# A change to a kernel

A Trainium2 kernel in raw Bass. Each change is traced through the code before it is run; then its result is given, and at the end why.

## The inputs

From the reference program:

~~~python
kernel_name = 'mk_gnn_preln_d2_gnn_r32_b66fb5'
~~~

The reference program's inputs, by name, type and shape:

~~~text
x: float32 [625, 256]
src: int32 [10625]
dst: int32 [10625]
edge_weight: float32 [10625]
L0_gnn_W0: float32 [512, 256]
L0_gnn_b0: float32 [256]
L0_gnn_W1: float32 [512, 256]
L0_gnn_b1: float32 [256]
L0_gnn_W2: float32 [512, 256]
L0_gnn_b2: float32 [256]
L0_gnn_Wf: float32 [1024, 256]
L0_gnn_bf: float32 [256]
L1_gnn_W: float32 [256, 256]
L1_gnn_bias: float32 [256]
L1_gnn_gamma: float32 [256]
L1_gnn_beta: float32 [256]
~~~

## The kernel

This version passes the check below. Parts that the changes do not touch are left out, as marked.

~~~python
from contextlib import ExitStack
import concourse.bass as bass
from concourse import mybir
F32 = mybir.dt.float32
F32R = mybir.dt.float32r
BF16 = mybir.dt.bfloat16
F16 = mybir.dt.float16
I32 = mybir.dt.int32
U8 = mybir.dt.uint8
ALU = mybir.AluOpType
ACT = mybir.ActivationFunctionType
AX = mybir.AxisListType
P = 128
NODES = 625
EDGES = 10625
D = 256
KF = D // P
LAYERS = 3
NB = 5
BLK = NODES // NB
EP = 125
TILES = EDGES // EP
PER = TILES // NB
NODES_E = NODES + 1
HALVES = ((0, 312), (312, NODES_E))
KINDS = 4
WINDOW = 28
MARGIN = 10
PRE = PER + 2
RING = 46
OH = (NB - 1) * BLK + P
SLOW = 5
STAGES = 5
LOW_AFTER = (44, 56, 74)
HEAD_AFTER = 60
EPS = 1e-5
SCALAR_TILES = (0, 6, 10)
assert EP * TILES == EDGES and PER * NB == TILES and BLK * NB == NODES
def window_base(t):
    c, j = divmod(t, PER)
    return BLK * c + 22 * (j // 3) + 7 * (j % 3) - MARGIN
def window_pieces(r):
    out = []
    for t in range(TILES):
        base = window_base(t)
        lo, hi = max(base, BLK * r), min(base + WINDOW, BLK * (r + 1))
        if lo < hi:
            out.append((t, lo - base, lo - BLK * r, hi - lo))
    return out
def last_block(t):
    return min((window_base(t) + WINDOW - 1) // BLK, NB - 1)
class Steps:
    def __init__(self, eng, sem):
        self.eng, self.sem, self.n = eng, sem, 0
    def add(self, ins):
        self.n += 1
        ins.then_inc(self.sem, 1)
        return self.n
    def wait(self, n=None):
        self.eng.wait_ge(self.sem, self.n if n is None else n)
class Groups:
    def __init__(self, filled, banks):
        self.filled, self.banks = filled, banks
        self.index, self.bank, self.read, self.earlier = {}, {}, {}, {}
        self.last = {b: None for b in range(len(banks))}
        self.turn = 0
    def plan(self, names, read, first, banks=None):
        for i, name in enumerate(names):
            b = banks[i] if banks and banks[i] is not None else self.spare[self.turn % len(self.spare)]
            self.turn += not banks or banks[i] is None
            self.index[name] = len(self.index)
            self.bank[name], self.read[name] = self.banks[b], (read, first + i)
            self.earlier[name], self.last[b] = self.last[b], name
    def wait_free(self, eng, name):
        if self.earlier[name] is not None:
            eng.wait_ge(*self.read[self.earlier[name]])
    def wait_filled(self, eng, name):
        eng.wait_ge(self.filled, self.index[name] + 1)
def gnn_kernel(nc, x, src, dst, edge_weight, W0, b0, W1, b1, W2, b2, Wf, bf, W4, b4, gamma, beta, out):
    with ExitStack() as ctx:
        def psum(name, shape, dt):
            return ctx.enter_context(nc.psum_tensor(name, shape, dt))
        def sem(name):
            return ctx.enter_context(nc.semaphore(name))
        arena_base = (nc.sbuf_base + 31) // 32 * 32
        arena_top = [0]
        def size(shape, dt):
            n = 1
            for s in shape[1:]:
                n *= s
            return (n * {F32: 4, F32R: 4, I32: 4, BF16: 2, F16: 2}[dt] + 31) // 32 * 32
        def sb(name, shape, dt):
            t = nc.alloc_sbuf_tensor_at(name, shape, dt, offset=arena_base + arena_top[0])
            arena_top[0] += size(shape, dt)
            return t
        def overlay(start, end, specs):
            made = []
            for name, shape, dt in specs:
                made.append(nc.alloc_sbuf_tensor_at(name, shape, dt, offset=arena_base + start))
                start += size(shape, dt)
            assert start <= end, (start, end)
            return made
        ident = sb("ident", [P, P], F32)
# ... lines 104 to 106 left out
        zeros_bf = sb("zeros_bf", [EP, P], BF16)
        base_id = sb("base_id", [EP, NB, 18], F32)
        flag = sb("flag", [1, 1], I32)
        edge_rows_i = sb("edge_rows_i", [TILES, 2, EP], I32)
        edge_rows = sb("edge_rows", [TILES, 3, EP], F32)
        edge_cols = sb("edge_cols", [EP, 3, TILES], F32)
        weight_rest = sb("weight_rest", [EP, 2, TILES], F32)
        weight_parts = sb("weight_parts", [EP, 3, TILES], BF16)
        parts_f = sb("parts_f", [EP, 3, TILES], F32)
# ... lines 116 to 124 left out
        x_in = sb("x_in", [BLK, NB, D], F32)
        bf_all = sb("bf_all", [BLK, D], F32)
        vec_rows = sb("vec_rows", [6 * KF, P], F32)
        vecs = sb("vecs", [P, 6 * KF], F32)
        stats = sb("stats", [P, NB, 6], F32)
        moments = sb("moments", [P, NB, 2], F32)
        rstd = sb("rstd", [P, NB], F32)
# ... lines 132 to 137 left out
        RAW = 3
        raw = [sb(f"raw{i}", [P, 2 * KF, D], F32) for i in range(RAW)]
        wd = [[sb(f"wd{l}_{s}", [P, KF, D], F32R) for s in ("hi", "lo")] for l in range(LAYERS)]
        wb = [[sb(f"wb{l}_{s}", [P, KF, D], F32R) for s in ("hi", "lo")] for l in range(LAYERS)]
        wf01 = [sb(f"wf01_{s}", [P, 2 * KF, D], F32R) for s in ("hi", "lo")]
# ... lines 143 to 166 left out
        fence = ctx.enter_context(nc.sbuf_tensor("arena", [P, arena_top[0] + 32], U8))
# ... lines 168 to 173 left out
        bias_loaded = sem("bias_loaded")
        raw_loaded = [sem(f"raw_loaded{i}") for i in range(RAW)]
        ident_ready = sem("ident_ready")
        constants_ready = sem("constants_ready")
        pool_steps = sem("pool_steps")
        vector_steps = sem("vector_steps")
        edge_rows_ready = sem("edge_rows_ready")
        edge_cols_ready = sem("edge_cols_ready")
        parts_ready = sem("parts_ready")
        window_ready = sem("window_ready")
        high_window_ready = sem("high_window_ready")
        weighted_windows_ready = sem("weighted_windows_ready")
# ... lines 186 to 196 left out
        variance_ready = sem("variance_ready")
        std_ready = sem("std_ready")
        norm_ready = sem("norm_ready")
        h0_ready = sem("h0_ready")
# ... lines 201 to 209 left out
        u_lo_ready = sem("u_lo_ready")
# ... lines 211 to 217 left out
        weights_t_lo = sem("weights_t_lo")
        vecs_ready = sem("vecs_ready")
        xb_ready = sem("xb_ready")
# ... lines 221 to 224 left out
        h4_lo_ready = sem("h4_lo_ready")
# ... lines 226 to 229 left out
        QUADS = [(f, h) for h in range(2) for f in range(KF)]
        AGG = [(f, h) for f in range(KF) for h in range(2)]
        ROWS = ((0, 4), (4, 5))
        TURNS = [[(r, s) for s in range(4)] for r in range(NB)] + [[(r, 4) for r in range(4)], [(4, 4)]]
        WT_EARLY = 7
        Y_GROUPS = [[(0, b) for b in range(4)], [(0, 4)], [(1, 0), (1, 1)], [(1, 2), (1, 3), (1, 4)]]
        groups = Groups(filled, bank)
        groups.spare = (5, 6, 7)
# ... lines 238 to 246 left out
        groups.spare, groups.turn = (4, 5, 6, 7), 0
# ... lines 248 to 252 left out
        for l in range(1, LAYERS):
            groups.plan([("u", l, b) for b in range(2)], u_lo_ready, NB * l + 1)
            if l == 1:
                groups.plan([("wt", i) for i in range(1, WT_EARLY)], weights_t_lo, 2)
            groups.plan([("u", l, b) for b in range(2, NB)], u_lo_ready, NB * l + 3)
            groups.plan([("own", l, q) for q in range(4)], own_ready, 4 * l + 1)
            groups.plan([("z", l, q) for q in range(4)], z_read, 4 * l + 1, banks=range(4))
            groups.plan([("head", l, b) for b in range(NB)], x1_added, NB * l + 1, banks=(0, 1, None, None, None))
        groups.plan([("head", LAYERS, b) for b in range(NB)], x1_added, NB * LAYERS + 1)
        groups.plan([("wt", i) for i in range(WT_EARLY, len(TURNS))], weights_t_lo, WT_EARLY + 1)
        groups.plan([("h4", b) for b in range(NB)], h4_lo_ready, 1, banks=(0, 1, 2, 3, None))
        groups.plan([("g", b) for b in range(NB)], u_lo_ready, NB * LAYERS + 1)
        groups.plan([("agg", q) for q in range(4)], y_ready, 1, banks=range(4))
        groups.plan([("y", i) for i in range(len(Y_GROUPS))], out_ready, 1)
# ... lines 267 to 274 left out
        def _(sp):
# ... lines 276 to 286 left out
            for i, pairs in enumerate(Y_GROUPS):
# ... lines 288 to 290 left out
                sp.dma_start(out[BLK * b:BLK * (b + n), P * f:P * (f + 1)].rearrange("(b p) d -> p b d", p=BLK),
                             x_in[:, b:b + n, P * f:P * (f + 1)]).then_inc(out_stored, 16)
            sp.wait_ge(out_stored, 16 * len(Y_GROUPS))
        @block.gpsimd
        def _(pool):
            step = Steps(pool, pool_steps)
            step.add(pool.memset(ident[:, :], 0.0))
            step.wait()
            pool.affine_select(out=ident[:, :], in_=ident[:, :], compare_op=ALU.not_equal, fill=1.0,
                               base=0, pattern=[[-1, P]], channel_multiplier=1).then_inc(ident_ready, 1)
            pool.iota(base_id[:, :, :].rearrange("p c (a b) -> p c a b", b=3),
                      [[BLK, NB], [22, 6], [7, 3]], base=-MARGIN, channel_multiplier=0,
                      allow_small_or_imprecise_dtypes=True).then_inc(constants_ready, 1)
            pool.iota(node_id[:, :], [[1, OH]], base=0, channel_multiplier=0,
                      allow_small_or_imprecise_dtypes=True).then_inc(constants_ready, 1)
            pool.memset(ones_f[:, :], 1.0)
            pool.memset(zeros_bf[:, :], 0.0)
            pool.memset(counts[:, :, NODES:NODES_E].bitcast(F32), 0.0)
            pool.memset(h0_hi[:, :, NODES:NODES_E].bitcast(F32), 0.0)
# ... lines 310 to 312 left out
            for k in range(3):
                step.add(pool.tensor_copy(weight_parts[:, k, :], w))
                step.wait()
                if k < 2:
                    step.add(pool.tensor_tensor(weight_rest[:, k, :], w, weight_parts[:, k, :], ALU.subtract))
                    step.wait()
                    w = weight_rest[:, k, :]
            def weighted_windows(c, first=1):
                pool.wait_ge(window_ready, c + 1)
                hot = dst_hot[:, PER * c:PER * (c + 1), :, :]
                for k in range(first, KINDS):
                    part = weight_parts[:, k - 1, PER * c:PER * (c + 1)].unsqueeze(2).to_broadcast([EP, PER, WINDOW])
                    ins = pool.tensor_tensor(hot[:, :, k, :], hot[:, :, 0, :], part, ALU.mult)
                ins.then_inc(weighted_windows_ready, 1)
            def difference(l):
                r = raw[l]
                pool.wait_ge(raw_loaded[l], 16)
                pool.tensor_tensor(r[:, 0:KF, :], r[:, 0:KF, :], r[:, KF:2 * KF, :], ALU.subtract).then_inc(w_diff, 1)
            def low_part(n_hi, lo, source, hi):
                pool.wait_ge(w_hi, n_hi)
                pool.tensor_tensor(lo, source, hi.bitcast(F32), ALU.subtract).then_inc(w_lo_pool, 1)
            def sum_weights(g):
                r, s = divmod(g, NB)
                pool.wait_ge(block_copied, g + 1)
                part = stage[:, g % STAGES, :, :]
                step.add(pool.tensor_tensor(part[:, 1, :], part[:, 1, :], part[:, 2, :], ALU.add))
                step.wait()
                pool.tensor_tensor(weights[:, s, BLK * r:BLK * (r + 1)], part[:, 0, :], part[:, 1, :],
                                   ALU.add).then_inc(weights_summed, 1)
            weighted_windows(0, first=2)
            low_part(1, wb[0][1][:, :, :], raw[0][:, KF:2 * KF, :], wb[0][0][:, :, :])
            difference(0)
            weighted_windows(1)
            low_part(2, wd[0][1][:, :, :], raw[0][:, 0:KF, :], wd[0][0][:, :, :])
            weighted_windows(2)
            difference(1)
            difference(2)
            pool.tensor_copy(parts_f[:, :, :], weight_parts[:, :, :]).then_inc(parts_ready, 1)
            for g in range(NB * NB):
                sum_weights(g)
                if g == 4:
                    weighted_windows(3)
                    pool.wait_ge(bias_loaded, 16)
                    pool.wait_ge(h0_ready, NB)
                    pool.tensor_tensor(x_in[:, :, :], x_in[:, :, :],
                                       bf_all[:, :].unsqueeze(1).to_broadcast([BLK, NB, D]), ALU.add).then_inc(xb_ready, 1)
                if g == 9:
                    weighted_windows(4)
            pool.wait_ge(block_built, NB * NB)
# ... lines 362 to 378 left out
        def _(dve):
            step = Steps(dve, vector_steps)
            dve.wait_ge(edges_loaded, 32)
            dve.tensor_copy(edge_rows[:, 0:2, :], edge_rows_i[:, :, :]).then_inc(edge_rows_ready, 1)
            stds = [0]
            def inverse_std(o, variance):
                stds[0] += 1
                dve.tensor_scalar(o, variance, EPS, None, ALU.add).then_inc(variance_ready, 1)
                dve.wait_ge(std_ready, stds[0])
                step.add(dve.reciprocal(o, o))
                step.wait()
            def moments_of(b):
                step.add(dve.bn_stats(stats[0:BLK, b, :], x_in[:, b, :]))
            def scale_shift(blocks, ready):
                for b in blocks:
                    step.wait(step.n - len(blocks) + 1 if b == blocks[0] else None)
                    last = dve.bn_aggr(moments[0:BLK, b, :], stats[0:BLK, b, :])
                step.add(last)
                step.wait()
                lo, hi = blocks[0], blocks[-1] + 1
                inverse_std(rstd[0:BLK, lo:hi], moments[0:BLK, lo:hi, 1])
                dve.scalar_tensor_tensor(out=shift[0:BLK, lo:hi], in0=moments[0:BLK, lo:hi, 0], scalar=-1.0,
                                         in1=rstd[0:BLK, lo:hi], op0=ALU.mult, op1=ALU.mult).then_inc(ready, 1)
            groups.wait_filled(dve, "edges")
            e3 = groups.bank["edges"][0:EP, 0:3 * TILES].rearrange("p (v t) -> p v t", v=3)
# ... lines 404 to 406 left out
            step.add(dve.tensor_tensor(rel[:, :, :], edge_cols[:, 1, :].rearrange("p (c j) -> p c j", c=NB),
                                       base_id[:, :, 0:PER], ALU.subtract))
            step.wait()
            dve.wait_ge(constants_ready, 3)
            def plain_window(c):
                hot = dst_hot[:, PER * c:PER * (c + 1), :, :]
                ids = node_id[:, 0:WINDOW].unsqueeze(1).to_broadcast([EP, PER, WINDOW])
                at = rel[:, c, :].unsqueeze(2).to_broadcast([EP, PER, WINDOW])
                dve.tensor_tensor(hot[:, :, 0, :], ids, at, ALU.is_equal).then_inc(window_ready, 1)
            def high_window(c):
                hot = dst_hot[:, PER * c:PER * (c + 1), :, :]
                dve.wait_ge(pool_steps, 2)
                dve.wait_ge(window_ready, c + 1)
                part = weight_parts[:, 0, PER * c:PER * (c + 1)].unsqueeze(2).to_broadcast([EP, PER, WINDOW])
                dve.tensor_tensor(hot[:, :, 1, :], hot[:, :, 0, :], part, ALU.mult).then_inc(high_window_ready, 1)
            def source_tile(t):
                if t not in SCALAR_TILES:
                    dve.tensor_scalar(src_hot[:, t % RING, :], node_id[:, :], edge_cols[:, 0, t:t + 1], None,
                                      ALU.is_equal).then_inc(src_hot_vector, 1)
# ... lines 426 to 446 left out
            def low_rows(name, b, n):
                dve.wait_ge(u_hi_ready, n)
                dve.tensor_tensor(u_lo[:, b, :], groups.bank[name][0:BLK, 0:D], u_hi[:, b, :].bitcast(F32),
                                  ALU.subtract).then_inc(u_lo_ready, 1)
# ... lines 451 to 468 left out
            def low_part(n_hi, lo, source, hi):
                dve.wait_ge(w_hi, n_hi)
                dve.tensor_tensor(lo, source, hi.bitcast(F32), ALU.subtract).then_inc(w_lo_vector, 1)
            def low_parts(i):
                if i == 0:
                    low_part(3, wf01[1][:, 0:KF, :], raw[0][:, 0:KF, :], wf01[0][:, 0:KF, :])
                if i in (1, 2):
                    low_part(2 * i + 2, wb[i][1][:, :, :], raw[i][:, KF:2 * KF, :], wb[i][0][:, :, :])
                    low_part(2 * i + 3, wd[i][1][:, :, :], raw[i][:, 0:KF, :], wd[i][0][:, :, :])
                if i == 2:
                    low_part(8, wf01[1][:, KF:2 * KF, :], raw[0][:, KF:2 * KF, :], wf01[0][:, KF:2 * KF, :])
            def count_columns(i):
                lo, hi = ROWS[i]
                groups.wait_filled(dve, ("cnt", i))
                c = groups.bank[("cnt", i)][0:BLK, 0:2 * (hi - lo)].rearrange("p (r two) -> p r two", two=2)[:, :, 0]
                step.add(dve.tensor_scalar(count_cols[:, 0, lo:hi], c, 1.0, None, ALU.max))
                step.wait()
                dve.reciprocal(count_cols[:, 0, lo:hi], count_cols[:, 0, lo:hi])
                dve.tensor_scalar(count_cols[:, 1, lo:hi], c, 1.0, None, ALU.min).then_inc(count_cols_ready, 1)
            def add_head(l, b):
                if l == 0 and b == 0:
                    dve.wait_ge(xb_ready, 1)
                groups.wait_filled(dve, ("head", l, b))
                dve.wait_ge(x1_added, NB * (l - 1) + b + 1) if l else None
                dve.tensor_tensor(x_in[:, b, :], x_in[:, b, :], groups.bank[("head", l, b)][0:BLK, 0:D],
                                  ALU.add).then_inc(x1_added, 1)
            dve.wait_ge(flag_ready, 1)
            general = dve.value_load(flag[0:1, 0:1], min_val=0, max_val=1)
            with dve.If(general > 0):
                dve.wait_ge(parts_ready, 1)
                for r in range(NB):
                    with dve.Fori(0, PER) as j:
                        for i in range(SLOW):
# ... lines 502 to 534 left out
            def turned(i, t):
                b, pairs = groups.bank[("wt", i)], TURNS[i]
                r, s = pairs[0]
                if len(pairs) == 1:
                    return b[0:BLK, 0:BLK], t[:, r, BLK * s:BLK * (s + 1)]
                if pairs[1][0] == r:
                    return b[0:BLK, 0:4 * BLK], t[:, r, BLK * s:BLK * (s + 4)]
                return b[0:BLK, 0:4 * BLK].rearrange("p (r n) -> p r n", r=4), t[:, r:r + 4, BLK * s:BLK * (s + 1)]
            def z_step(l, q):
                f, h = QUADS[q]
                a, e = HALVES[h]
                n = 4 * l + q + 1
                groups.wait_filled(dve, ("z", l, q))
                if l == 0 and f == 0:
                    dve.wait_ge(count_rows_ready, 1 if h == 0 else 3)
                    dve.wait_ge(constants_ready, 4)
                dve.tensor_tensor(pre_t[:, f, a:e], groups.bank[("z", l, q)][:, 0:e - a], inv_count[:, a:e],
                                  ALU.mult).then_inc(z_read, 1)
                dve.wait_ge(z_read, n)
                dve.wait_ge(own_masked, n)
                dve.tensor_tensor(pre_t[:, f, a:e], pre_t[:, f, a:e], own[:, f, a:e], ALU.add).then_inc(z_ready, 1)
            def h_low(l, q):
                f, h = QUADS[q]
                a, e = HALVES[h]
                dve.wait_ge(h_hi_ready, NB + 4 * l + q + 1)
                dve.scalar_tensor_tensor(out=h_lo[l + 1][:, f, a:e], in0=pre_t[:, f, a:e], scalar=0.0,
                                         in1=h_hi[l + 1][:, f, a:e].bitcast(F32), op0=ALU.max,
                                         op1=ALU.subtract).then_inc(h_lo_ready, 1)
            def turned_low(i):
                dve.wait_ge(weights_t_hi, i + 1)
                p, lo = turned(i, weights_lo)
                dve.tensor_tensor(lo, p, turned(i, weights_hi)[1].bitcast(F32), ALU.subtract).then_inc(weights_t_lo, 1)
            for l in range(LAYERS):
                if l >= 1:
# ... lines 569 to 571 left out
                                turned_low(i)
                        low_rows(("u", l, b), b, NB * l + b + 1)
                z_step(l, 0)
                z_step(l, 1)
                if l == 0:
                    count_columns(1)
                h_low(l, 0)
                h_low(l, 1)
                if l == 0:
                    turned_low(0)
# ... lines 582 to 588 left out
            for part in ((0, 1, 2), (3, 4)):
                for b in part:
                    add_head(LAYERS, b)
                for b in part:
                    dve.wait_ge(x1_added, NB * LAYERS + b + 1)
                    moments_of(b)
                scale_shift(part, norm4_ready)
            for b in range(NB):
                dve.wait_ge(h4_hi_ready, b + 1)
                t2 = groups.bank[("h4", b)][:, 0:KF * BLK].rearrange("p (f n) -> p f n", f=KF)
                cols = slice(BLK * b, BLK * (b + 1))
                dve.tensor_tensor(h4_lo[:, :, cols], t2, h4_hi[:, :, cols].bitcast(F32),
                                  ALU.subtract).then_inc(h4_lo_ready, 1)
            for b in range(NB):
                low_rows(("g", b), b, NB * LAYERS + b + 1)
            vec = lambda k, f: vecs[:, KF * k + f:KF * k + f + 1]
            for f in range(KF):
                for h, (a, e) in enumerate(HALVES):
                    q = AGG.index((f, h))
                    groups.wait_filled(dve, ("agg", q))
                    step.add(dve.bn_stats(stats[:, 2 * f + h, :], groups.bank[("agg", q)][:, 0:min(e, NODES) - a]))
                step.wait()
                step.add(dve.bn_aggr(moments[:, f, :], stats[:, 2 * f:2 * f + 2, :].rearrange("p a b -> p (a b)")))
                step.wait()
                stds[0] += 1
                dve.tensor_scalar(rstd[:, f:f + 1], moments[:, f, 1:2], EPS, None, ALU.add).then_inc(variance_ready, 1)
                step.add(dve.tensor_tensor(shift[:, f:f + 1], moments[:, f, 0:1], vec(3, f), ALU.add))
                step.wait()
                step.add(dve.tensor_tensor(shift[:, f:f + 1], vec(3, f), shift[:, f:f + 1], ALU.subtract))
                dve.wait_ge(std_ready, stds[0])
                step.add(dve.reciprocal(rstd[:, f:f + 1], rstd[:, f:f + 1]))
                step.wait()
                step.add(dve.tensor_tensor(rstd[:, f:f + 1], rstd[:, f:f + 1], vec(4, f), ALU.mult))
                step.wait()
                dve.scalar_tensor_tensor(out=shift[:, f:f + 1], in0=shift[:, f:f + 1], scalar=rstd[:, f:f + 1],
                                         in1=vec(5, f), op0=ALU.mult, op1=ALU.add).then_inc(bn_ready, 1)
            for i, pairs in enumerate(Y_GROUPS):
                f, b = pairs[0]
# ... lines 627 to 629 left out
                dve.tensor_tensor(o, o, groups.bank[("y", i)][0:BLK, 0:P * n].rearrange("p (b d) -> p b d", b=n),
                                  ALU.add).then_inc(out_ready, 1)
        @block.scalar
        def _(act):
            act.dma_start(edge_rows[:, 2, :], edge_weight.rearrange("(t p) -> t p", p=EP)).then_inc(edge_weights_loaded, 16)
            act.dma_start(x_in[:, :, :], x.rearrange("(b p) d -> p b d", p=BLK)).then_inc(x_loaded, 16)
            copy = lambda o, i: nc.scalar.activation(o, i, ACT.Copy)
            stds = [0]
            def root(o):
                stds[0] += 1
                act.wait_ge(variance_ready, stds[0])
                nc.scalar.activation(o, o, ACT.Sqrt).then_inc(std_ready, 1)
            def high_part(o, i):
                copy(o, i).then_inc(w_hi, 1)
            tiles_made = [0]
            def source_tile(t):
                if tiles_made[0]:
                    act.wait_ge(src_hot_scalar, tiles_made[0])
                tiles_made[0] += 1
                nc.scalar.activation(distance[:, :], node_id[:, :], ACT.Abs, bias=edge_cols[:, 0, t:t + 1],
                                     scale=-1.0).then_inc(distance_ready, 1)
                act.wait_ge(distance_ready, tiles_made[0])
                nc.scalar.activation(src_hot[:, t % RING, :], distance[:, :], ACT.Relu, bias=1.0,
                                     scale=-1.0).then_inc(src_hot_scalar, 1)
            def high_rows(name, b):
                groups.wait_filled(act, name)
                copy(u_hi[:, b, :], groups.bank[name][0:BLK, 0:D]).then_inc(u_hi_ready, 1)
            def own_terms(l):
                for q, (f, h) in enumerate(QUADS):
                    a, e = HALVES[h]
                    groups.wait_filled(act, ("own", l, q))
                    if l >= 1:
                        act.wait_ge(z_ready, 4 * (l - 1) + q + 1)
                    nc.scalar.activation(own[:, f, a:e], groups.bank[("own", l, q)][:, 0:e - a], ACT.Identity,
                                         bias=vecs[:, KF * l + f:KF * l + f + 1]).then_inc(own_ready, 1)
            act.wait_ge(edge_cols_ready, 1)
            act.wait_ge(constants_ready, 3)
            source_tile(0)
            act.wait_ge(raw_loaded[0], 16)
            high_part(wb[0][0][:, :, :], raw[0][:, KF:2 * KF, :])
            root(rstd[0:BLK, 0:NB])
            act.wait_ge(norm_ready, 1)
            for b in range(NB):
                nc.scalar.activation(h0[:, b, :], x_in[:, b, :], ACT.Relu, bias=shift[0:BLK, b:b + 1],
                                     scale=rstd[0:BLK, b:b + 1]).then_inc(h0_ready, 1)
            for b in range(NB):
                if b == 3:
                    source_tile(6)
                groups.wait_filled(act, ("h0", b))
                t2 = groups.bank[("h0", b)][:, 0:KF * BLK].rearrange("p (f n) -> p f n", f=KF)
                copy(h0_hi[:, :, BLK * b:BLK * (b + 1)], t2).then_inc(h_hi_ready, 1)
            source_tile(10)
            high_rows(("u", 0, 0), 0)
            act.wait_ge(w_diff, 1)
            high_part(wd[0][0][:, :, :], raw[0][:, 0:KF, :])
            for b in range(1, NB):
                high_rows(("u", 0, b), b)
            act.wait_ge(vecs_ready, 1)
            def copy_block(g):
                r, s = divmod(g, NB)
                act.wait_ge(block_built, g + 1)
                if g >= STAGES:
                    act.wait_ge(weights_summed, g - STAGES + 1)
                copy(counts[:, s, BLK * r:BLK * (r + 1)], built[g % NB][0:BLK, 0, 0:BLK])
                copy(stage[:, g % STAGES, :, :], built[g % NB][0:BLK, 1:KINDS, 0:BLK]).then_inc(block_copied, 1)
            for r in range(NB):
                for s in range(NB):
                    copy_block(NB * r + s)
                if r == 0:
                    own_terms(0)
                    act.wait_ge(raw_loaded[0], 32)
                    high_part(wf01[0][:, 0:KF, :], raw[0][:, 0:KF, :])
                    act.wait_ge(w_diff, 3)
                if r in (1, 2):
                    high_part(wb[r][0][:, :, :], raw[r][:, KF:2 * KF, :])
# ... lines 705 to 707 left out
            def count_row(k, i):
                lo, hi = ROWS[i]
                groups.wait_filled(act, ("row", k, i))
                copy((inv_count, has_edge)[k][:, BLK * lo:BLK * hi],
                     groups.bank[("row", k, i)][:, 0:BLK * (hi - lo)]).then_inc(count_rows_ready, 1)
            count_row(0, 0)
            count_row(1, 0)
            act.wait_ge(raw_loaded[1], 32)
            high_part(wf23_hi[:, :, :], raw[1][:, :, :])
            def turned(i):
                b, pairs = groups.bank[("wt", i)], TURNS[i]
                r, s = pairs[0]
                if len(pairs) == 1:
                    return b[0:BLK, 0:BLK], weights_hi[:, r, BLK * s:BLK * (s + 1)]
                if pairs[1][0] == r:
                    return b[0:BLK, 0:4 * BLK], weights_hi[:, r, BLK * s:BLK * (s + 4)]
                return (b[0:BLK, 0:4 * BLK].rearrange("p (r n) -> p r n", r=4),
                        weights_hi[:, r:r + 4, BLK * s:BLK * (s + 1)])
            def turned_high(i):
                groups.wait_filled(act, ("wt", i))
                p, hi = turned(i)
                copy(hi, p).then_inc(weights_t_hi, 1)
            for l in range(LAYERS):
# ... lines 731 to 737 left out
                for q, (f, h) in enumerate(QUADS):
                    a, e = HALVES[h]
                    if l == 0 and q == 2:
                        turned_high(0)
                        count_row(0, 1)
                        count_row(1, 1)
                    act.wait_ge(z_ready, 4 * l + q + 1)
                    nc.scalar.activation(h_hi[l + 1][:, f, a:e], pre_t[:, f, a:e], ACT.Relu).then_inc(h_hi_ready, 1)
                if l == 0:
                    act.wait_ge(raw_loaded[2], 32)
                    high_part(w4[0][:, :, :], raw[2][:, 0:KF, :])
            act.wait_ge(h_lo_ready, 4 * LAYERS)
            n = 0
            for part in ((0, 1, 2), (3, 4)):
                root(rstd[0:BLK, part[0]:part[-1] + 1])
                n += 1
                act.wait_ge(norm4_ready, n)
                for b in part:
                    nc.scalar.activation(h4_rows[:, b, :], x_in[:, b, :], ACT.Relu, bias=shift[0:BLK, b:b + 1],
                                         scale=rstd[0:BLK, b:b + 1]).then_inc(h4_rows_ready, 1)
            for b in range(NB):
                groups.wait_filled(act, ("h4", b))
                t2 = groups.bank[("h4", b)][:, 0:KF * BLK].rearrange("p (f n) -> p f n", f=KF)
                copy(h4_hi[:, :, BLK * b:BLK * (b + 1)], t2).then_inc(h4_hi_ready, 1)
            for b in range(NB):
                high_rows(("g", b), b)
            for f in range(KF):
                root(rstd[:, f:f + 1])
                act.wait_ge(bn_ready, f + 1)
                for h, (a, e) in enumerate(HALVES):
                    e = min(e, NODES)
                    q = AGG.index((f, h))
                    nc.scalar.activation(pre_t[:, f, a:e], groups.bank[("agg", q)][:, 0:e - a], ACT.Relu,
                                         bias=shift[:, f:f + 1], scale=rstd[:, f:f + 1]).then_inc(y_ready, 1)
        @block.tensor
        def _(pe):
            def three(o, lhs, rhs, start, stop):
                (lh, ll), (rh, rl) = lhs, rhs
                pe.matmul(o, lh, rh, start=start, stop=False)
                pe.matmul(o, ll, rh, start=False, stop=False)
                return pe.matmul(o, lh, rl, start=False, stop=stop)
            def fill(name):
                groups.wait_free(pe, name)
                return groups.bank[name]
            pe.wait_ge(ident_ready, 1)
            pe.wait_ge(edge_rows_ready, 1)
            pe.wait_ge(edge_weights_loaded, 16)
# ... lines 785 to 792 left out
            def turn_h0(b):
                pe.wait_ge(h0_ready, b + 1)
                o = fill(("h0", b))
                for f in range(KF):
                    ins = pe.transpose(o[:, BLK * f:BLK * (f + 1)], h0[:, b, P * f:P * (f + 1)], ident[0:BLK, 0:BLK])
                ins.then_inc(filled, 1)
            def project(name, b, lhs, rhs):
                o = fill(name)
                for k in range(len(lhs)):
                    ins = three(o[0:BLK, 0:D], lhs[k], rhs[k], k == 0, k == len(lhs) - 1)
                ins.then_inc(filled, 1)
            def feature_rows(hi, lo, b):
                return [(hi[:, k, BLK * b:BLK * (b + 1)], lo[:, k, BLK * b:BLK * (b + 1)]) for k in range(KF)]
            def neighbour_terms(l, blocks=range(NB)):
                for b in blocks:
                    if l == 0:
                        pe.wait_ge(h0_lo_ready, b + 1)
                        pe.wait_ge(*LO_WB0)
                    elif b in (0, 2):
                        pe.wait_ge(h_lo_ready, 4 * (l - 1) + (2 if b == 0 else 4))
                    project(("u", l, b), b, feature_rows(h_hi[l], h_lo[l], b),
                            [(wb[l][0][:, k, :], wb[l][1][:, k, :]) for k in range(KF)])
            def own_terms(l):
                for q, (f, h) in enumerate(QUADS):
                    a, e = HALVES[h]
                    o = fill(("own", l, q))
                    fc = slice(P * f, P * (f + 1))
                    for k in range(KF):
                        ins = three(o[:, 0:e - a], (wd[l][0][:, k, fc], wd[l][1][:, k, fc]),
                                    (h_hi[l][:, k, a:e], h_lo[l][:, k, a:e]), k == 0, k == KF - 1)
                    ins.then_inc(filled, 1)
            def head(l):
                (wh, c), (wl, _) = wf_of(l, 0), wf_of(l, 1)
                for b in range(NB):
                    if l == LAYERS and b in (0, 2):
                        pe.wait_ge(h_lo_ready, 4 * (l - 1) + (2 if b == 0 else 4))
                    project(("head", l, b), b, feature_rows(h_hi[l], h_lo[l], b),
                            [(wh[:, c + k, :], wl[:, c + k, :]) for k in range(KF)])
            def edges_into(i, r, low):
                cols = groups.bank[("cnt", i)][0:BLK, 2 * (r - ROWS[i][0]):2 * (r - ROWS[i][0]) + 2]
                parts = [counts, counts_lo] if low else [counts]
                pe.wait_ge(block_copied, NB * (r + 1))
                for part in parts:
                    for s in range(NB):
                        ins = pe.matmul(cols, part[:, s, BLK * r:BLK * (r + 1)], ones_r[:, :],
                                        start=(s == 0 and part is counts), stop=(s == NB - 1 and part is parts[-1]),
                                        skip_group_check=True)
                return ins
            def count_rows(i):
                pe.wait_ge(count_cols_ready, i + 1)
                lo, hi = ROWS[i]
                for k in range(2):
                    o = fill(("row", k, i))
                    for b in range(lo, hi):
                        ins = pe.matmul(o[:, BLK * (b - lo):BLK * (b - lo + 1)],
                                        count_cols[:, k, b:b + 1].to_broadcast([BLK, P]), ident[0:BLK, 0:BLK],
                                        start=True, stop=True)
                    ins.then_inc(filled, 1)
            def first_counts(low):
                fill(("cnt", 0))
                for r in range(*ROWS[0]):
                    ins = edges_into(0, r, low)
                ins.then_inc(filled, 1)
# ... lines 856 to 861 left out
            def between(r):
                if r == 0:
                    pe.wait_ge(*LO_WD0)
                    own_terms(0)
                if r == 1:
                    pe.wait_ge(*LO_WF0)
                    head(0)
# ... lines 869 to 901 left out
                def wait_tile(t):
                    made[t in SCALAR_TILES] += 1
                    if t in SCALAR_TILES:
                        pe.wait_ge(src_hot_scalar, made[1])
                    else:
                        pe.wait_ge(src_hot_vector, made[0])
                    if t % PER == 0:
                        pe.wait_ge(high_window_ready, 1)
                        pe.wait_ge(weighted_windows_ready, t // PER + 1)
# ... lines 911 to 913 left out
                    def place(s, i):
                        t, c0, n0, n = pieces[i]
                        return pe.matmul(built[s][:, :, n0:n0 + n], src_hot[:, t % RING, BLK * s:BLK * s + P],
                                         dst_hot[:, t, :, c0:c0 + n], start=(i == 0), stop=(i == len(pieces) - 1),
                                         skip_group_check=True)
# ... lines 919 to 967 left out
            def turn_weights(indices):
                pe.wait_ge(weights_summed, NB * NB)
                for i in indices:
                    o = fill(("wt", i))
                    for n, (r, s) in enumerate(TURNS[i]):
                        ins = pe.transpose(o[0:BLK, BLK * n:BLK * (n + 1)], weights[:, s, BLK * r:BLK * (r + 1)],
                                           ident[0:BLK, 0:BLK])
                    ins.then_inc(filled, 1)
# ... lines 976 to 995 left out
                pe.wait_ge(*(LO_WF1 if l == 1 else LO_WF23))
                head(l)
            head(LAYERS)
            for b in range(NB):
                pe.wait_ge(h4_rows_ready, b + 1)
                o = fill(("h4", b))
                for f in range(KF):
                    ins = pe.transpose(o[:, BLK * f:BLK * (f + 1)], h4_rows[:, b, P * f:P * (f + 1)], ident[0:BLK, 0:BLK])
                ins.then_inc(filled, 1)
            pe.wait_ge(*LO_W4)
            for b in range(NB):
                pe.wait_ge(h4_lo_ready, b + 1)
                project(("g", b), b, feature_rows(h4_hi, h4_lo, b), [(w4[0][:, k, :], w4[1][:, k, :]) for k in range(KF)])
            pe.wait_ge(u_lo_ready, NB * (LAYERS + 1))
            for q, (f, h) in enumerate(AGG):
                a, e = HALVES[h]
                o = fill(("agg", q))
                for k in range(NB):
                    ins = three(o[:, 0:e - a], (u_hi[:, k, P * f:P * (f + 1)], u_lo[:, k, P * f:P * (f + 1)]),
                                (weights_hi[:, k, a:e], weights_lo[:, k, a:e]), k == 0, k == NB - 1)
                ins.then_inc(filled, 1)
            for i, pairs in enumerate(Y_GROUPS):
# ... lines 1018 to 1022 left out
_INS = ['x', 'src', 'dst', 'edge_weight', 'L0_gnn_W0', 'L0_gnn_b0', 'L0_gnn_W1', 'L0_gnn_b1', 'L0_gnn_W2', 'L0_gnn_b2',
        'L0_gnn_Wf', 'L0_gnn_bf', 'L1_gnn_W', 'L1_gnn_bias', 'L1_gnn_gamma', 'L1_gnn_beta']
def kernel(**inputs):
# ... lines 1026 to 1030 left out
    for name in _INS:
        a = _np.ascontiguousarray(inputs[name])
        arrays[f"in_{name}_dram"] = a
        args.append(nc.dram_tensor(f"in_{name}_dram", a.shape, mybir.dt.from_np(a.dtype), kind="ExternalInput").ap())
    args.append(nc.dram_tensor("out_dram", (NODES, D), F32, kind="ExternalOutput").ap())
# ... lines 1036 to 1038 left out
~~~

## The check

Each version is built for the chip and then run in the instruction-level simulator with its race detector on. The run must end, and the outputs must be finite and agree with the reference within bounds. A version can fail by a data race, a semaphore race, a deadlock, NaN or inf, wrong values, a read of memory that it has not written, or a refusal by the build. The simulator fills memory that was never written with NaN and refuses most reads of bytes that still belong to an earlier tile. The race detector takes semaphore waits and drains, with what follows from them, as order. Queue order serves between TensorE's matmuls and transposes, except in the row-tile case below; on another engine it does not order a compute instruction's write after an earlier compute instruction's read, whatever the distance. It also counts as data races, when nothing orders them, two engines on one PSUM bank and 32-partition quadrant, reads included; two matmuls from different row tiles of one tiling mode into one bank and quadrant; and two Pool instructions in which different Q7 cores both read or both write the same 16 partitions, the cores being counted from each operand's start partition. A wait on an engine's compute instruction covers its earlier compute instructions. Most reads of SBUF or PSUM bytes last written under another tensor's name are refused, padding included.

## Change 1, to the kernel above

~~~diff
--- before.py
+++ after.py
@@ -31,8 +31,8 @@
 OH = (NB - 1) * BLK + P
 SLOW = 5
 STAGES = 5
-LOW_AFTER = (44, 56, 74)
-HEAD_AFTER = 60
+LOW_AFTER = (33, 53, 74)
+HEAD_AFTER = 46
 EPS = 1e-5
 SCALAR_TILES = (0, 6, 10)
 assert EP * TILES == EDGES and PER * NB == TILES and BLK * NB == NODES
@@ -107,6 +107,8 @@
         zeros_bf = sb("zeros_bf", [EP, P], BF16)
         base_id = sb("base_id", [EP, NB, 18], F32)
         flag = sb("flag", [1, 1], I32)
+        eps = sb("eps", [P, 1], F32)
+        root_table = sb("root_table", [1, 1], F32)
         edge_rows_i = sb("edge_rows_i", [TILES, 2, EP], I32)
         edge_rows = sb("edge_rows", [TILES, 3, EP], F32)
         edge_cols = sb("edge_cols", [EP, 3, TILES], F32)
@@ -231,7 +233,7 @@
         AGG = [(f, h) for f in range(KF) for h in range(2)]
         ROWS = ((0, 4), (4, 5))
         TURNS = [[(r, s) for s in range(4)] for r in range(NB)] + [[(r, 4) for r in range(4)], [(4, 4)]]
-        WT_EARLY = 7
+        WT_EARLY = 4
         Y_GROUPS = [[(0, b) for b in range(4)], [(0, 4)], [(1, 0), (1, 1)], [(1, 2), (1, 3), (1, 4)]]
         groups = Groups(filled, bank)
         groups.spare = (5, 6, 7)
@@ -253,14 +255,16 @@
         for l in range(1, LAYERS):
             groups.plan([("u", l, b) for b in range(2)], u_lo_ready, NB * l + 1)
             if l == 1:
-                groups.plan([("wt", i) for i in range(1, WT_EARLY)], weights_t_lo, 2)
+                groups.plan([("wt", i) for i in range(1, WT_EARLY)], weights_t_lo, 2, banks=(0, 1, None, None, None, None))
             groups.plan([("u", l, b) for b in range(2, NB)], u_lo_ready, NB * l + 3)
             groups.plan([("own", l, q) for q in range(4)], own_ready, 4 * l + 1)
             groups.plan([("z", l, q) for q in range(4)], z_read, 4 * l + 1, banks=range(4))
             groups.plan([("head", l, b) for b in range(NB)], x1_added, NB * l + 1, banks=(0, 1, None, None, None))
         groups.plan([("head", LAYERS, b) for b in range(NB)], x1_added, NB * LAYERS + 1)
-        groups.plan([("wt", i) for i in range(WT_EARLY, len(TURNS))], weights_t_lo, WT_EARLY + 1)
-        groups.plan([("h4", b) for b in range(NB)], h4_lo_ready, 1, banks=(0, 1, 2, 3, None))
+        groups.plan([("wt", WT_EARLY)], weights_t_lo, WT_EARLY + 1)
+        groups.plan([("h4", b) for b in range(3)], h4_lo_ready, 1, banks=(0, 1, 2))
+        groups.plan([("wt", i) for i in range(WT_EARLY + 1, len(TURNS))], weights_t_lo, WT_EARLY + 2)
+        groups.plan([("h4", b) for b in (3, 4)], h4_lo_ready, 4, banks=(3, None))
         groups.plan([("g", b) for b in range(NB)], u_lo_ready, NB * LAYERS + 1)
         groups.plan([("agg", q) for q in range(4)], y_ready, 1, banks=range(4))
         groups.plan([("y", i) for i in range(len(Y_GROUPS))], out_ready, 1)
@@ -303,6 +307,7 @@
                       allow_small_or_imprecise_dtypes=True).then_inc(constants_ready, 1)
             pool.iota(node_id[:, :], [[1, OH]], base=0, channel_multiplier=0,
                       allow_small_or_imprecise_dtypes=True).then_inc(constants_ready, 1)
+            pool.memset(eps[:, :], EPS)
             pool.memset(ones_f[:, :], 1.0)
             pool.memset(zeros_bf[:, :], 0.0)
             pool.memset(counts[:, :, NODES:NODES_E].bitcast(F32), 0.0)
@@ -343,19 +348,19 @@
             low_part(1, wb[0][1][:, :, :], raw[0][:, KF:2 * KF, :], wb[0][0][:, :, :])
             difference(0)
             weighted_windows(1)
+            pool.wait_ge(bias_loaded, 16)
+            pool.wait_ge(h0_ready, NB)
+            pool.wait_ge(norm_ready, 1)
+            pool.tensor_tensor(x_in[:, :, :], x_in[:, :, :],
+                               bf_all[:, :].unsqueeze(1).to_broadcast([BLK, NB, D]), ALU.add).then_inc(xb_ready, 1)
             low_part(2, wd[0][1][:, :, :], raw[0][:, 0:KF, :], wd[0][0][:, :, :])
             weighted_windows(2)
             difference(1)
             difference(2)
-            pool.tensor_copy(parts_f[:, :, :], weight_parts[:, :, :]).then_inc(parts_ready, 1)
             for g in range(NB * NB):
                 sum_weights(g)
                 if g == 4:
                     weighted_windows(3)
-                    pool.wait_ge(bias_loaded, 16)
-                    pool.wait_ge(h0_ready, NB)
-                    pool.tensor_tensor(x_in[:, :, :], x_in[:, :, :],
-                                       bf_all[:, :].unsqueeze(1).to_broadcast([BLK, NB, D]), ALU.add).then_inc(xb_ready, 1)
                 if g == 9:
                     weighted_windows(4)
             pool.wait_ge(block_built, NB * NB)
@@ -381,22 +386,18 @@
             dve.wait_ge(edges_loaded, 32)
             dve.tensor_copy(edge_rows[:, 0:2, :], edge_rows_i[:, :, :]).then_inc(edge_rows_ready, 1)
             stds = [0]
-            def inverse_std(o, variance):
-                stds[0] += 1
-                dve.tensor_scalar(o, variance, EPS, None, ALU.add).then_inc(variance_ready, 1)
-                dve.wait_ge(std_ready, stds[0])
-                step.add(dve.reciprocal(o, o))
-                step.wait()
             def moments_of(b):
                 step.add(dve.bn_stats(stats[0:BLK, b, :], x_in[:, b, :]))
             def scale_shift(blocks, ready):
                 for b in blocks:
                     step.wait(step.n - len(blocks) + 1 if b == blocks[0] else None)
                     last = dve.bn_aggr(moments[0:BLK, b, :], stats[0:BLK, b, :])
-                step.add(last)
+                last.then_inc(variance_ready, 1)
+                stds[0] += 1
+                dve.wait_ge(std_ready, stds[0])
+                lo, hi = blocks[0], blocks[-1] + 1
+                step.add(dve.reciprocal(rstd[0:BLK, lo:hi], rstd[0:BLK, lo:hi]))
                 step.wait()
-                lo, hi = blocks[0], blocks[-1] + 1
-                inverse_std(rstd[0:BLK, lo:hi], moments[0:BLK, lo:hi, 1])
                 dve.scalar_tensor_tensor(out=shift[0:BLK, lo:hi], in0=moments[0:BLK, lo:hi, 0], scalar=-1.0,
                                          in1=rstd[0:BLK, lo:hi], op0=ALU.mult, op1=ALU.mult).then_inc(ready, 1)
             groups.wait_filled(dve, "edges")
@@ -495,6 +496,8 @@
             dve.wait_ge(flag_ready, 1)
             general = dve.value_load(flag[0:1, 0:1], min_val=0, max_val=1)
             with dve.If(general > 0):
+                dve.wait_ge(pool_steps, 6)
+                dve.tensor_copy(parts_f[:, :, :], weight_parts[:, :, :]).then_inc(parts_ready, 1)
                 dve.wait_ge(parts_ready, 1)
                 for r in range(NB):
                     with dve.Fori(0, PER) as j:
@@ -572,9 +575,9 @@
                                 turned_low(i)
                         low_rows(("u", l, b), b, NB * l + b + 1)
                 z_step(l, 0)
-                z_step(l, 1)
                 if l == 0:
                     count_columns(1)
+                z_step(l, 1)
                 h_low(l, 0)
                 h_low(l, 1)
                 if l == 0:
@@ -594,11 +597,15 @@
                     moments_of(b)
                 scale_shift(part, norm4_ready)
             for b in range(NB):
+                if b == 3:
+                    turned_low(WT_EARLY)
                 dve.wait_ge(h4_hi_ready, b + 1)
                 t2 = groups.bank[("h4", b)][:, 0:KF * BLK].rearrange("p (f n) -> p f n", f=KF)
                 cols = slice(BLK * b, BLK * (b + 1))
                 dve.tensor_tensor(h4_lo[:, :, cols], t2, h4_hi[:, :, cols].bitcast(F32),
                                   ALU.subtract).then_inc(h4_lo_ready, 1)
+            for i in range(WT_EARLY + 1, len(TURNS)):
+                turned_low(i)
             for b in range(NB):
                 low_rows(("g", b), b, NB * LAYERS + b + 1)
             vec = lambda k, f: vecs[:, KF * k + f:KF * k + f + 1]
@@ -608,10 +615,10 @@
                     groups.wait_filled(dve, ("agg", q))
                     step.add(dve.bn_stats(stats[:, 2 * f + h, :], groups.bank[("agg", q)][:, 0:min(e, NODES) - a]))
                 step.wait()
-                step.add(dve.bn_aggr(moments[:, f, :], stats[:, 2 * f:2 * f + 2, :].rearrange("p a b -> p (a b)")))
-                step.wait()
                 stds[0] += 1
-                dve.tensor_scalar(rstd[:, f:f + 1], moments[:, f, 1:2], EPS, None, ALU.add).then_inc(variance_ready, 1)
+                dve.bn_aggr(moments[:, f, :],
+                            stats[:, 2 * f:2 * f + 2, :].rearrange("p a b -> p (a b)")).then_inc(variance_ready, 1)
+                dve.wait_ge(variance_ready, stds[0])
                 step.add(dve.tensor_tensor(shift[:, f:f + 1], moments[:, f, 0:1], vec(3, f), ALU.add))
                 step.wait()
                 step.add(dve.tensor_tensor(shift[:, f:f + 1], vec(3, f), shift[:, f:f + 1], ALU.subtract))
@@ -635,10 +642,12 @@
             act.dma_start(x_in[:, :, :], x.rearrange("(b p) d -> p b d", p=BLK)).then_inc(x_loaded, 16)
             copy = lambda o, i: nc.scalar.activation(o, i, ACT.Copy)
             stds = [0]
-            def root(o):
+            act.wait_ge(ident_ready, 1)
+            nc.scalar.activation(root_table[:, :], ident[0:1, 0:1], ACT.Sqrt)
+            def root(o, variance):
                 stds[0] += 1
                 act.wait_ge(variance_ready, stds[0])
-                nc.scalar.activation(o, o, ACT.Sqrt).then_inc(std_ready, 1)
+                nc.scalar.activation(o, variance, ACT.Sqrt, bias=eps[0:o.shape[0], :]).then_inc(std_ready, 1)
             def high_part(o, i):
                 copy(o, i).then_inc(w_hi, 1)
             tiles_made = [0]
@@ -654,8 +663,9 @@
             def high_rows(name, b):
                 groups.wait_filled(act, name)
                 copy(u_hi[:, b, :], groups.bank[name][0:BLK, 0:D]).then_inc(u_hi_ready, 1)
-            def own_terms(l):
-                for q, (f, h) in enumerate(QUADS):
+            def own_terms(l, quads=range(4)):
+                for q in quads:
+                    f, h = QUADS[q]
                     a, e = HALVES[h]
                     groups.wait_filled(act, ("own", l, q))
                     if l >= 1:
@@ -667,7 +677,7 @@
             source_tile(0)
             act.wait_ge(raw_loaded[0], 16)
             high_part(wb[0][0][:, :, :], raw[0][:, KF:2 * KF, :])
-            root(rstd[0:BLK, 0:NB])
+            root(rstd[0:BLK, 0:NB], moments[0:BLK, 0:NB, 1])
             act.wait_ge(norm_ready, 1)
             for b in range(NB):
                 nc.scalar.activation(h0[:, b, :], x_in[:, b, :], ACT.Relu, bias=shift[0:BLK, b:b + 1],
@@ -695,8 +705,9 @@
             for r in range(NB):
                 for s in range(NB):
                     copy_block(NB * r + s)
+                    if r == 0 and s:
+                        own_terms(0, (s - 1,))
                 if r == 0:
-                    own_terms(0)
                     act.wait_ge(raw_loaded[0], 32)
                     high_part(wf01[0][:, 0:KF, :], raw[0][:, 0:KF, :])
                     act.wait_ge(w_diff, 3)
@@ -749,20 +760,24 @@
             act.wait_ge(h_lo_ready, 4 * LAYERS)
             n = 0
             for part in ((0, 1, 2), (3, 4)):
-                root(rstd[0:BLK, part[0]:part[-1] + 1])
+                root(rstd[0:BLK, part[0]:part[-1] + 1], moments[0:BLK, part[0]:part[-1] + 1, 1])
                 n += 1
                 act.wait_ge(norm4_ready, n)
                 for b in part:
                     nc.scalar.activation(h4_rows[:, b, :], x_in[:, b, :], ACT.Relu, bias=shift[0:BLK, b:b + 1],
                                          scale=rstd[0:BLK, b:b + 1]).then_inc(h4_rows_ready, 1)
             for b in range(NB):
+                if b == 3:
+                    turned_high(WT_EARLY)
                 groups.wait_filled(act, ("h4", b))
                 t2 = groups.bank[("h4", b)][:, 0:KF * BLK].rearrange("p (f n) -> p f n", f=KF)
                 copy(h4_hi[:, :, BLK * b:BLK * (b + 1)], t2).then_inc(h4_hi_ready, 1)
+            for i in range(WT_EARLY + 1, len(TURNS)):
+                turned_high(i)
             for b in range(NB):
                 high_rows(("g", b), b)
             for f in range(KF):
-                root(rstd[:, f:f + 1])
+                root(rstd[:, f:f + 1], moments[:, f, 1:2])
                 act.wait_ge(bn_ready, f + 1)
                 for h, (a, e) in enumerate(HALVES):
                     e = min(e, NODES)
@@ -996,7 +1011,10 @@
                 pe.wait_ge(*(LO_WF1 if l == 1 else LO_WF23))
                 head(l)
             head(LAYERS)
+            turn_weights((WT_EARLY,))
             for b in range(NB):
+                if b == 3:
+                    turn_weights(range(WT_EARLY + 1, len(TURNS)))
                 pe.wait_ge(h4_rows_ready, b + 1)
                 o = fill(("h4", b))
                 for f in range(KF):
@@ -1006,11 +1024,12 @@
             for b in range(NB):
                 pe.wait_ge(h4_lo_ready, b + 1)
                 project(("g", b), b, feature_rows(h4_hi, h4_lo, b), [(w4[0][:, k, :], w4[1][:, k, :]) for k in range(KF)])
-            pe.wait_ge(u_lo_ready, NB * (LAYERS + 1))
             for q, (f, h) in enumerate(AGG):
                 a, e = HALVES[h]
                 o = fill(("agg", q))
                 for k in range(NB):
+                    if q == 0:
+                        pe.wait_ge(u_lo_ready, NB * LAYERS + k + 1)
                     ins = three(o[:, 0:e - a], (u_hi[:, k, P * f:P * (f + 1)], u_lo[:, k, P * f:P * (f + 1)]),
                                 (weights_hi[:, k, a:e], weights_lo[:, k, a:e]), k == 0, k == NB - 1)
                 ins.then_inc(filled, 1)
~~~

### Trace

1. The hunks, in order:
- `LOW_AFTER` (44,56,74)→(33,53,74), `HEAD_AFTER` 60→46: Vector program positions.
- New SBUF `eps` [128,1] and `root_table` [1,1].
- `WT_EARLY` 7→4; `wt`, `h4` plans and banks.
- Pool: `eps` memset, bias add on `x_in` moved earlier, `parts_f` copy removed.
- Vector: epsilon add dropped, `variance_ready` now on `bn_aggr`; `parts_f` copied inside the `If`; `count_columns(1)` before `z_step(l, 1)`; late `turned_low`.
- Scalar: `Sqrt` warm-up, `root(o, variance)` with bias `eps`, `own_terms(0)` interleaved with copies, late `turned_high`.
- Tensor: late `turn_weights`, per-`k` `u_lo_ready` wait.

2. Who writes `eps` before the first root? `pool.memset(eps[:, :], EPS)` has no increment. It stands after the two iotas, which give `constants_ready` 1 and 2. Scalar waits for 3; the third increment is in lines left out. A second chain is printed: `high_window` on Vector waits `pool_steps` ≥ 2, and step 2 is the first `weight_parts` copy, after the memset. A Vector increment behind that wait carries it to Scalar. The call's place relative to the first `scale_shift` is left out. The bias is [125,1] for a [125,5] or [128,1] for a [128,1] operand, legal for ACTIVATE. `root_table` reads `ident[0:1, 0:1]` = 1.0 after `ident_ready`; nothing reads its output.

3. Statistics chain. `last.then_inc(variance_ready, 1)` covers the earlier `bn_aggr`s. `root` waits for 1, reads `moments`, writes `rstd`; Vector waits `std_ready` 1, then takes the reciprocal. Its later read of `moments` is ordered through that round trip, replacing the removed step wait. Both sides count 1, 2, 3, 4, 5 (all blocks, two parts, two features). In the last pair Vector waits `variance_ready` itself before reading `moments[:, f, 0:1]`.

4. Scalar writes `rstd`, which Scalar also read earlier. Is that an unordered write after read? The h0 reads increment `h0_ready`; Pool waits for 5 before `xb_ready`; Vector waits `xb_ready` in `add_head(0, 0)`; later `variance_ready` 2 and 3 carry it. For the last roots, the h4 reads give `h4_rows_ready`, PE waits for it, and `("agg", q)` filled brings it back to Vector and to `variance_ready` 4. The same path orders the overwrites of `moments` and `shift`.

5. Bias add. Vector's `bn_stats` reads of `x_in` are covered by `pool.wait_ge(norm_ready, 1)`, Scalar's by `h0_ready` ≥ 5. Could the early wait hang? Before h0, Scalar needs `ident_ready`, `edge_cols_ready`, `constants_ready`, its own `distance_ready`, `raw_loaded[0]`, `variance_ready` 1 and `norm_ready`; `w_diff` 1 comes after h0 there, and Pool issues `difference(0)` before this wait anyway. `low_part(2)` needs `w_hi` 2, made after h0. `bias_loaded` comes from a DMA in omitted lines; if its queue first waited on `w_lo_pool` 2 it would hang, which no printed line shows.

6. `parts_f`. Pool steps: ident 1, then copy 2, subtract 3, copy 4, subtract 5, copy 6. So `dve.wait_ge(pool_steps, 6)` covers all three parts, and `parts_ready` precedes the slow path's reads.

7. `LOW_AFTER[0]` = 33. `low_part(3, ...)` needs `w_hi` 3, which Scalar makes after the r = 0 copies and own terms. Block row 0 takes windows below 125: tile 18 has base 125+7-10 = 122, tile 19 has 129. Tiles 0..18 suffice and are made by 33. PE's `own_terms(0)` needs `LO_WD0`, from Pool's `low_part(2)`, which needs windows 0 and 1 only. At 46, `add_head(0, b)` needs row 1: tile 35 has base 250+7-10 = 247, so tiles to 35. `head(0)` waits `LO_WF0`, satisfied by the low part at 33. Its five groups on spare banks drain because Vector reads all five there. At 53, `w_hi` 4 and 5 follow row 1's copies. No cycle in the printed lines.

8. Interleaved own terms. Scalar does block 0, block 1, own 0, block 2, own 1, block 3, own 2, block 4, own 3. Row 0's five blocks use five `built` banks and need no copies first. PE's `between(0)` comes as row 0's follow-up; own 3 can wait for own 0's bank, which Scalar releases after block 1. If PE began block 7 before `between(0)` this would lock, since `block_copied` 3 would be needed; that loop is left out and the name and argument of `between(r)` point the other way.

9. `TURNS` holds five lists plus two, so its length is 7 and the old late range was empty. Now early: 1, 2, 3 with banks 0, 1, spare and reads 2, 3, 4. Late plan order: wt4 (read 5), h4 0..2 (1..3), wt5, wt6 (6, 7), h4 3, 4 (4, 5). PE issues `turn_weights((4,))`, h4 0, 1, 2, wt5, wt6, h4 3, 4: equal, so `filled` indices match. Vector lows run 4, then 5 and 6: counts 5, 6, 7. Scalar's highs follow the same order.

10. Bank waits at the end, with spare banks T..T+3 cyclic: last heads T, T+1, T+2, T+3, T; wt4 T+1 after head 1; wt5 T+2 after head 2; wt6 T+3 after head 3; h4 4 on T after head 4. Vector adds heads 3 and 4 after the first `scale_shift`, which needs only Scalar. Then g0 on T+1 waits wt4, g1 wt5, g2 wt6, g3 h4 4, g4 g0. Vector reaches all of these before its g lows block it.

11. Agg: at q = 0, k = 0 the wait is `u_lo_ready` 16, middle k = 2 is 18, last 20. Vector issued `turned_low(5)` and `(6)` before g0's low row, so 16 covers `weights_lo`, and through `weights_t_hi` also `weights_hi`. Later quadrants follow 20. `u_hi` rewrites follow the filled g groups, after PE's earlier reads.

12. Does anything overwrite `weights` before the late transposes? `h4_rows`, `h4_hi` or others may be overlays; those lines are left out and cannot be judged.

13. `count_columns(1)` earlier: it waits on `("cnt", 1)` and, through `step.wait()`, on Vector's own steps. The z banks are 0..3, distinct, so PE reaches it without `z_read` from z_step 1 on the printed plan. It writes `count_cols` column 4, disjoint from 0..3. SBUF grows by 64 bytes.

14. Weighing: no printed line gives a fault. The riskiest new access is the late transpose of `weights` and its halves' use in agg; the halves are closed by `pe.wait_ge(u_lo_ready, NB * LAYERS + k + 1)` behind the `turned_low` loop. The remaining risk is omitted overlays and the omitted PE build order. The forecast is a pass.

Verdict before the run: it passes the check (chance of passing: 75 in 100).

### Result

The version passed the check.

## Why change 1 passed

A near version deadlocked:

~~~text
DeadlockException: Deadlock detected!
simulate(): machine quiescent with 19 timeline(s) still parked — deadlock:
  core 0 I-1415: parked on SemWait { wait: SyncWait { sync_type: semaphore, id: 111, ant_name: Some("vector_steps"), wait_mode: sem_ge_imm, wait_value: Some(12), wait_reg: None }, receive_overhead_ns: 7 }
  core 0 I-144: parked on SemWait { wait: SyncWait { sync_type: semaphore, id: 159, ant_name: Some("out_ready"), wait_mode: sem_ge_imm, wait_value: Some(1), wait_reg: None }, receive_overhead_ns: 0 }
[cut]
~~~

From that version to this one:

~~~diff
--- before.py
+++ after.py
@@ -182,4 +182,5 @@
         edge_rows_ready = sem("edge_rows_ready")
         edge_cols_ready = sem("edge_cols_ready")
+        parts_ready = sem("parts_ready")
         window_ready = sem("window_ready")
         high_window_ready = sem("high_window_ready")
@@ -497,6 +498,6 @@
             with dve.If(general > 0):
                 dve.wait_ge(pool_steps, 6)
-                step.add(dve.tensor_copy(parts_f[:, :, :], weight_parts[:, :, :]))
-                step.wait()
+                dve.tensor_copy(parts_f[:, :, :], weight_parts[:, :, :]).then_inc(parts_ready, 1)
+                dve.wait_ge(parts_ready, 1)
                 for r in range(NB):
                     with dve.Fori(0, PER) as j:
~~~

The fragile place is the `parts_f` copy that now stands inside `with dve.If(general > 0):`. `Steps.add` raises its Python count `n` when the program is built, whether or not the branch runs, and `step.wait()` later waits for that count. The deciding rule comes from the code of `Steps`: an increment that a branch may skip, and that the other arm does not match, must not be counted by waits outside the branch.

The near version used `step.add(dve.tensor_copy(parts_f[:, :, :], weight_parts[:, :, :]))` inside the branch. When the branch is skipped, `vector_steps` stays one behind the Python count, so a later `step.add` followed by `step.wait()` waits for one more than the semaphore reaches, and Vector stops there. The message shows I-1415 parked on `vector_steps` at 12 and I-144 parked on `out_ready` at 1, so no output addition completed. The message does not name the branch, but the two runs show that it was skipped: taken, the near version's copy makes its increment and the count is right again. Left-out lines hide which `step.wait` holds the value 12.

This version uses `.then_inc(parts_ready, 1)` and `dve.wait_ge(parts_ready, 1)`. Both stand inside the same branch and leave `step.n` alone. Taken, the wait is met by its own copy; skipped, neither exists. `dve.wait_ge(pool_steps, 6)` is safe too, since Pool makes those six steps unconditionally. Apart from the declaration of `parts_ready`, the two versions differ in nothing else, which ties the deadlock to these lines.

On a chip. No chip run of this version is shown, and a pass in the simulator leaves that open.

The trace in hindsight. The forecast was right. Step 6 came closest: it recounts `pool_steps` to 6 correctly and orders the copy before the slow path's reads, but it asks only about the taken branch. It never asks what a skipped branch leaves behind in a semaphore, so the real risk is closed in part. The recount gives tile bases 122, 129 and 247, `TURNS` length 7, five `variance_ready` increments, and `u_lo_ready` waits 16, 18 and 20.

Steps 2, 5, 7, 8, 12 and 13 rested in part on left-out lines. The pass settles, for the simulator, the doubts about `bias_loaded`, the PE order around `between(r)`, and overlays over `weights`. The taken branch was not run, so the pass says nothing of it.

To carry over. When work moves into a runtime `If`, check that no semaphore increment inside it that the other arm does not match is counted at build time by a helper such as `Steps`, whose later waits stand outside the branch. Keep the increment and its wait together in the branch on their own semaphore, as `parts_ready` is here.
